# A change to a kernel

A Trainium2 kernel in raw Bass. Each change is traced through the code before it is run; then its result is given, and at the end why.

## The inputs

From the reference program:

~~~python
kernel_name = 'mk_adaln_d1_jaxref_r4_f38356'
_drawn_inputs = setup_inputs
def setup_inputs(seed: int=0):
    np.random.seed(seed)
    _w = jnp.asarray
    def _L0_attn_setup():
        import jax, jax.numpy as jnp
        import numpy as np
        HEADS = 16
        DIM_HEAD = 64
        SCALE = DIM_HEAD ** (-0.5)
        key = jax.random.key(seed)
        k1, k2, k3 = jax.random.split(key, 3)
        B, N, D = (4, 1024, 256)
        inner = HEADS * DIM_HEAD
        x = jax.random.normal(k1, (B, N, D), dtype=jnp.float32)
        w_qkv = jax.random.normal(k2, (D, 3 * inner), dtype=jnp.float32) * D ** (-0.5)
        w_out = jax.random.normal(k3, (inner, D), dtype=jnp.float32) * inner ** (-0.5)
        b_out = jnp.zeros((D,), dtype=jnp.float32)
        return {'x': x, 'w_qkv': w_qkv, 'w_out': w_out, 'b_out': b_out}
    _L0_attn_in = _L0_attn_setup()
    def _L0_ffn_setup():
        import jax, jax.numpy as jnp
        import numpy as np
        B, S, F, E, K = (4, 256, 256, 8, 2)
        H = 4 * F
        key = jax.random.key(seed)
        ks = jax.random.split(key, 7)
        def xavier(k, shape):
            fan_in, fan_out = (shape[-2], shape[-1])
            scale = jnp.sqrt(6.0 / (fan_in + fan_out))
            return jax.random.uniform(k, shape, jnp.float32, -scale, scale)
        return {'x': jax.random.normal(ks[0], (B, S, F), jnp.float32), 'Wg': xavier(ks[1], (F, E)), 'bg': jnp.zeros((E,), jnp.float32), 'W1': xavier(ks[2], (E, F, H)), 'b1': jnp.zeros((E, H), jnp.float32), 'W2': xavier(ks[3], (E, H, F)), 'b2': jnp.zeros((E, F), jnp.float32)}
    _L0_ffn_in = _L0_ffn_setup()
    _L0_c = _w((lambda *s: np.random.randn(*s).astype(np.float32) * 0.05)(1, 256))
    _L0_wmod = _w((lambda *s: np.random.randn(*s).astype(np.float32) * 0.05)(256, 6 * 256) * 256 ** (-0.5))
    _d = {'L0_attn_x': _L0_attn_in['x'], 'L0_attn_w_qkv': _L0_attn_in['w_qkv'], 'L0_attn_w_out': _L0_attn_in['w_out'], 'L0_attn_b_out': _L0_attn_in['b_out'], 'L0_ffn_Wg': _L0_ffn_in['Wg'], 'L0_ffn_bg': _L0_ffn_in['bg'], 'L0_ffn_W1': _L0_ffn_in['W1'], 'L0_ffn_b1': _L0_ffn_in['b1'], 'L0_ffn_W2': _L0_ffn_in['W2'], 'L0_ffn_b2': _L0_ffn_in['b2'], 'L0_c': _L0_c, 'L0_wmod': _L0_wmod}
    _x0 = _d['L0_attn_x']
    _d['L0_attn_x'] = jax.random.normal(jax.random.fold_in(jax.random.key(seed), 1), (1, 4096, 256), dtype=_x0.dtype)
    del _x0
    return _d
def setup_inputs(seed=0):
    import zlib
    import numpy as np
    out = dict(_drawn_inputs(seed))
    spreads = {'L0_attn_b_out': (0.0, 0.32),
     'L0_ffn_bg': (0.0, 0.504),
     'L0_ffn_b1': (0.0, 0.512),
     'L0_ffn_b2': (0.0, 0.417)}
    factors = {}
    for name, (base, spread) in spreads.items():
        noise = np.random.default_rng([zlib.crc32(name.encode()), seed]).standard_normal(out[name].shape)
        drawn = base * np.exp(spread * noise) if base else spread * noise
        out[name] = jnp.asarray(drawn.astype(out[name].dtype))
    for name, factor in factors.items():
        out[name] = (out[name] * factor).astype(out[name].dtype)
    return out
~~~

## The kernel

This version passes the check below. Parts that the changes do not touch are left out, as marked.

~~~python
from contextlib import ExitStack
import concourse.bass as bass
from concourse import mybir
F32 = mybir.dt.float32
F32R = mybir.dt.float32r
BF16 = mybir.dt.bfloat16
F16 = mybir.dt.float16
I32 = mybir.dt.int32
ALU = mybir.AluOpType
ACT = mybir.ActivationFunctionType
AX = mybir.AxisListType.X
P = 128
N = 4096
D = 256
C = D // P
# ... lines 16 to 18 left out
TILES = N // P
HALF = N // 2
WHOLE = 12582912.0
ST = 4
SBN = TILES // ST
STOK = ST * P
E = 8
FH = 1024
M = FH // P
GT = 16
GROUPS = TILES // GT
PAIRS = TILES // 2
# ... lines 31 to 33 left out
HB = 3
# ... lines 35 to 38 left out
META = E + 2
# ... lines 40 to 45 left out
def bc(ap, axis, shape):
    return ap.unsqueeze(axis).to_broadcast(shape)
class Link:
    def __init__(self, eng, sem):
        self.eng, self.sem, self.base, self.n = eng, sem, 0, 0
    def link(self, ins):
        self.n += 1
        ins.then_inc(self.sem, 1)
        self.eng.wait_ge(self.sem, self.base + self.n)
# ... lines 55 to 67 left out
def adaln_block(nc, x, w_qkv, w_out, b_out, Wg, bg, W1, b1, W2, b2, cvec, wmod, out):
    ctx = ExitStack()
    with ctx:
        def sb(name, shape, dt, stack=ctx, side=None):
            return stack.enter_context(nc.sbuf_tensor(name, shape, dt, side=side))
        def sem(name):
            return ctx.enter_context(nc.semaphore(name))
        ps = ctx.enter_context(nc.psum_tensor("ps", [P, 8, 512], F32))
        ident = sb("ident", [P, P], F32)
        before_bf = sb("before_bf", [P, P], BF16)
        ones_bf = sb("ones_bf", [P, P], BF16)
        lane = sb("lane", [P, E], F32)
        list_start = sb("list_start", [P, E], F32)
        list_next = sb("list_next", [P, E], F32)
# ... lines 82 to 85 left out
        silu_b = sb("silu_b", [P, C, P], F32)
        modc = sb("modc", [P, 4, C], F32)
        shift_b = sb("shift_b", [P, C, P], F32)
        gates = sb("gates", [P, 2, D], F32)
        bo_bc = sb("bo_bc", [P, D], F32)
        wg_raw = sb("wg_raw", [P, C, E], F32)
        wg_mod = sb("wg_mod", [P, C, E], F32)
# ... lines 93 to 102 left out
        tick = sb("tick", [P, 1], F32)
        gid = sb("gid", [P, BI], I32)
# ... lines 105 to 119 stand in the diff
        xn = sb("xn", [P, ST, D], F32, a_stack)
        ctx_n = xn.rearrange("p t (a e) -> p (t a) e", e=P)
        ln_s = sb("ln_s", [P, TILES, 6], F32, a_stack)
        ln_a = sb("ln_a", [P, TILES, 2], F32, a_stack)
        ln_v = sb("ln_v", [P, TILES], F32, a_stack)
        ln_i = sb("ln_i", [P, TILES], I32, a_stack)
        ln_t = sb("ln_t", [P, TILES], F32, a_stack)
        ln_r = sb("ln_r", [P, TILES], F32, a_stack)
        ln_b = sb("ln_b", [P, TILES], F32, a_stack)
        h_gap = sb("h_gap", [P, 32], F32, a_stack)
        h_q = sb("h_q", [P, HB, 2, C, STOK], F32R, a_stack)
# ... lines 131 to 148 left out
        w1_hi = [sb("w1_hi0", [P, C, FH], F32R, b_stack)]
        w1_lo = [sb("w1_lo0", [P, C, FH], F32R, b_stack)]
        w2_hi = [sb("w2_hi0", [P, M, D], F32R, b_stack)]
        w2_lo = [sb("w2_lo0", [P, M, D], F32R, b_stack)]
        w1_raw = sb("w1_raw", [P, C, FH], F32, b_stack)
        w2_raw = sb("w2_raw", [P, M, D], F32, b_stack)
        listed = sb("listed", [P, BI, ROW], F32, b_stack)
# ... lines 156 to 167 stand in the diff
        rest = sb("rest", [P, GT, E], F32, bb_stack)
        pick = sb("pick", [P, 2, GT, E], F32, bb_stack)
        chosen_bf = sb("chosen_bf", [P, GROUPS, GT + 1, E], BF16, bb_stack)
        red = sb("red", [P, GT], F32, bb_stack)
        total = sb("total", [P, GT], F32, bb_stack)
        spot = sb("spot", [P, GT, E], F32, bb_stack)
# ... lines 174 to 178 left out
        meta = sb("meta", [P, TILES, META], F32, bb_stack)
# ... lines 180 to 219 left out
        s_bgr = sem("s_bgr")
# ... lines 221 to 229 left out
        s_x = [sem(f"s_xin{i}") for i in range(SBN)]
        s_kev = sem("s_kev")
        s_gate = sem("s_gate")
        s_ln = sem("s_ln")
        s_xn = sem("s_xn")
        s_xt = sem("s_xt")
        s_hhi = sem("s_hhi")
        s_hlo = sem("s_hlo")
        s_hlo0 = sem("s_hlo0")
# ... lines 239 to 252 left out
        s_ctxn = sem("s_ctxn")
# ... lines 254 to 256 left out
        s_fold = sem("s_fold")
        s_foldr = sem("s_foldr")
        s_at = sem("s_at")
        s_x1 = sem("s_x1")
        s_xo = [sem(f"s_xo{i}") for i in range(CHUNKS)]
# ... lines 262 to 270 stand in the diff
        s_rk = sem("s_rk")
        s_spot = sem("s_spot")
# ... lines 273 to 287 left out
        s_whi = sem("s_whi")
        s_wlo = sem("s_wlo")
# ... lines 290 to 310 left out
        s_dve = sem("s_dve")
# ... lines 312 to 318 left out
        KT, TR, CX = 4, 6, 7
        LN_OF = (0, 1, 1, 2, 2, 3, 3, 3)
# ... lines 321 to 329 stand in the diff
        x_t = x.rearrange("a (t p) d -> p (a t) d", p=P)
        out_t = out[0:N, :].rearrange("(t p) d -> p t d", p=P)
        def xt_bank(s, c):
            return (TR, CX)[c] if s == 1 else 2 + c if s == 0 else c
# ... lines 334 to 344 left out
        def after(eng, sem_, count):
            if count > 0:
                eng.wait_ge(sem_, count)
# ... lines 348 to 364 left out
        def _(sp):
# ... lines 366 to 410 left out
            for c in range(CHUNKS):
                store_x1(c)
                store_rows(c)
                if c == GCH + 1:
                    sp.wait_ge(s_wlo, 1)
# ... lines 416 to 428 left out
        def _(pool):
            pool.memset(ident[:, :], 0.0).then_inc(s_pool, 1)
            pool.memset(before_bf[:, :], 1.0).then_inc(s_pool, 1)
# ... lines 432 to 436 left out
            pool.memset(ones_bf[:, :], 1.0).then_inc(s_const, 1)
# ... lines 438 to 445 left out
            def w_low_k(c):
                pool.wait_ge(s_whqk, 2 * C + c + 1)
                pool.tensor_tensor(wqk_lo[:, c, HD:2 * HD], wqk_raw[:, c, HD:2 * HD], wqk_hi[:, c, HD:2 * HD].bitcast(F32), ALU.subtract).then_inc(s_wlk, 1)
            pool.wait_ge(s_hlo0, C)
# ... lines 450 to 457 stand in the diff
                split = s == SBN - 1 and i == ST - 1
                for half in range(2) if split else (None,):
                    hs = slice(half * J, (half + 1) * J) if split else slice(0, 2 * J)
                    ins = pool.tensor_tensor(q_n[:, s % 2, i, :].rearrange("p (h d) -> p h d", d=DH)[:, hs, :],
# ... lines 462 to 472 stand in the diff
                    for c in range(C):
# ... lines 474 to 488 stand in the diff
                      allow_small_or_imprecise_dtypes=True).then_inc(s_iota, 1)
            pool.iota(iota_hi[:, :], pattern=[[1, E * COLS]], base=0, channel_multiplier=0,
                      allow_small_or_imprecise_dtypes=True).then_inc(s_iota, 1)
            pool.iota(place_of[:, :, :], pattern=[[0, E], [P, COLS]], base=0, channel_multiplier=1,
# ... lines 493 to 505 stand in the diff
            pool.wait_ge(s_idxr, 1)
# ... lines 507 to 533 left out
            def scatter(gv, size):
                for i in range(size):
                    pool.wait_ge(s_y, gv * 3 + (i + 1 + THREE))
                    pool.sem_inc(s_turn_pool, 1)
                    pool.indirect_dma_start(out[:, :], bass.IndirectOffsetOnAxis(ap=y_id[:, i:i + 1], axis=0),
                                            y[:, i if size == 3 else BI + i, :], None, compute_op=ALU.add).then_inc(s_added, 16)
# ... lines 540 to 574 left out
        def _(act):
            act.sem_inc(s_gelu, FOUR)
            def h_hi(s, c):
                act.wait_ge(s_xt, s * C + (c + 1))
                if c == 0 and s >= HB:
                    act.wait_ge(s_kt, (s - HB + 1) * J)
                    after(act, s_hlo, (s - HB) * C)
                bank = xt_bank(s, c)
                hi = act.activation(h_q[:, s % HB, 0, c, :], ps[:, bank, :], ACT.Identity, bias=modc[:, 0, c:c + 1],
                                    scale=modc[:, 1, c:c + 1])
# ... lines 585 to 592 stand in the diff
                    after(act, s_xt, s * C)
                for t in tiles:
                    n = s * ST + t
                    last = act.activation(xn[:, t, :], x_all[:, n, :], ACT.Identity, bias=ln_b[:, n:n + 1], scale=ln_r[:, n:n + 1])
                if ST - 1 in tiles:
                    last.then_inc(s_xn, 1)
            def q_e(s, i):
                act.wait_ge(s_qs, s * ST + (i + 1))
                act.activation(q_exp[:, i % 2, :], q_exp[:, i % 2, :], ACT.Exp, scale=SCALE).then_inc(s_qe, 1)
            def k_ev(n):
                act.wait_ge(s_kT, n + 1)
                after(act, s_ctx, n - KR + 1)
                act.activation(k_tok[:, n % KR, :, :].rearrange("p t e -> p (t e)"), ps[:, TR, :], ACT.Copy).then_inc(s_kev, 1)
            def k_e(n):
# ... lines 607 to 609 left out
                act.activation(k_exp[:, n % 2, :], ps[:, KT + n % 2, :], ACT.Exp, bias=k_low[:, s % 2, j, 0:1]).then_inc(s_ke, 1)
                after(act, s_acc, n - 2 * J + 1)
                act.activation(k_alpha[:, s % 2, j:j + 1], k_low[:, 1 - s % 2, j, 0:1], ACT.Exp, scale=-1.0,
                               bias=k_low[:, s % 2, j, 0:1]).then_inc(s_al, 1)
            act.wait_ge(s_cTc, 1)
            act.activation(silu_t[:, :], silu_c[:, :], ACT.Exp, scale=-1.0).then_inc(s_silu_e, 1)
            def w_high(half, c):
                col = slice(half * 512, (half + 1) * 512)
                act.activation(wqk_hi[:, c, col], wqk_raw[:, c, col], ACT.Copy).then_inc(s_whqk, 1)
# ... lines 619 to 623 left out
            w_high(1, 0)
            w_high(1, 1)
# ... lines 626 to 631 stand in the diff
            q_e(0, 0)
            norm_x(1)
            q_e(0, 1)
            act.wait_ge(s_mod, 2)
            act.activation(gate_raw[:, :, :].rearrange("p k d -> p (k d)"), ps[:, MG, :], ACT.Copy).then_inc(s_modg, 1)
# ... lines 637 to 639 left out
            def wv_half(half):
                act.wait_ge(s_wvT, half + 1)
                act.activation(wvT[:, 4 * half:4 * half + 4, :].rearrange("p j f -> p (j f)"),
                               ps[:, 2 * half:2 * half + 2, :].rearrange("p b f -> p (b f)"), ACT.Copy).then_inc(s_wvTc, 1)
# ... lines 644 to 672 left out
            for b in range(4):
                act.wait_ge(s_cw, b + 1)
                act.activation(cw[:, 2 * b:2 * b + 2, :].rearrange("p j d -> p (j d)"), ps[:, b, :], ACT.Copy).then_inc(s_cwc, 1)
            def w_part(par, n):
                if n < 2:
                    act.activation(w1_hi[par][:, n, :], w1_raw[:, n, :], ACT.Copy).then_inc(s_whi, 1)
# ... lines 679 to 688 stand in the diff
            def lo_hot(c, ks=range(2)):
                g, cc = divmod(c, GCH)
                act.wait_ge(s_lohi, g + 1)
                after(act, s_idx, c - GCH + 1)
                for k in ks:
                    for i in range(CH):
                        act.activation(at_lo[:, cc, k, i, :], iota_lo[:, :], ACT.Abs, scale=-1.0, bias=spot_lo[:, g, k, cc * CH + i:cc * CH + i + 1]).then_inc(s_abs, 1)
# ... lines 696 to 718 stand in the diff
            lo_hot(CHUNKS - 1, range(1))
            act.wait_ge(s_const, CONSTS)
# ... lines 721 to 724 left out
            def block_full(n, units):
                act.wait_ge(s_bt, n + BI)
                for c in range(C):
                    act.activation(xT_full[:, c, 0:units * P], ps[:, XTB + c, 0:units * P], ACT.Identity,
                                   bias=modc[:, 2, c:c + 1], scale=modc[:, 3, c:c + 1]).then_inc(s_bfull, 1)
            for i in range(BI):
                act.wait_ge(s_bt, i + 1)
                for c in range(C):
                    act.activation(xT_full[:, c, i * P:(i + 1) * P], ps[:, XT0[i] + c, 0:P], ACT.Identity,
                                   bias=modc[:, 2, c:c + 1], scale=modc[:, 3, c:c + 1]).then_inc(s_bfull, 1)
            w = block_counter(act, "w_act")
            def expert(e, par, three, two, last):
                def rows_block(size, parts):
                    T = size * P
                    gv = now(act, g)
                    if parts:
                        act.wait_ge(s_wlo, now(act, w) + ONE)
# ... lines 742 to 745 left out
                    for k in range(M // 2):
# ... lines 747 to 753 left out
                        act.activation(hid_hi[:, m, 0:T], hid[:, m, 0:T], ACT.Copy).then_inc(s_hidhi, 1)
# ... lines 755 to 767 left out
        def _(dve):
# ... lines 769 to 800 left out
            def ln_shift(sbs):
                r = slice(sbs[0] * ST, (sbs[-1] + 1) * ST)
                dve.scalar_tensor_tensor(ln_b[:, r], ln_a[:, r, 0], -1.0, ln_r[:, r], ALU.mult, ALU.mult).then_inc(s_ln, 1)
# ... lines 804 to 808 left out
            def q_a(s, i):
# ... lines 810 to 815 left out
                dve.tensor_tensor(q_exp[:, i % 2, :].rearrange("p (h d) -> p h d", d=DH), q,
                                  bc(q_max[:, i % 2, :], 2, [P, 2 * J, DH]), ALU.subtract).then_inc(s_qs, 1)
# ... lines 818 to 821 left out
            def w_low(n):
                dve.wait_ge(s_whqk, n + 1)
                col = slice((n // C) * 512, (n // C + 1) * 512)
# ... lines 825 to 832 stand in the diff
            dve.wait_ge(s_silu_e, 1)
            link(dve.tensor_scalar(silu_t[:, :], silu_t[:, :], 1.0, None, ALU.add))
            link(dve.reciprocal(silu_t[:, :], silu_t[:, :]))
            link(dve.tensor_tensor(silu_c[:, :], silu_c[:, :], silu_t[:, :], ALU.mult))
            dve.tensor_copy(silu_b[:, :, :], bc(silu_c[:, :], 2, [P, C, P])).then_inc(s_silu, 1)
# ... lines 838 to 844 left out
            dve.tensor_scalar(modc[:, 1, :], modc[:, 1, :], 1.0, None, ALU.add).then_inc(s_modr, 1)
# ... lines 846 to 856 left out
            dve.tensor_copy(modc[:, 2:4, :].rearrange("p k c -> p (k c)"), ps[:, MB, 0:2 * C]).then_inc(s_modc, 1)
            q_a(0, 2)
            q_b(0, 1)
            dve.wait_ge(s_const, CONSTS)
            def gate_mod():
# ... lines 862 to 867 stand in the diff
                dve.wait_ge(s_modg, 1)
                dve.tensor_scalar(gate_s[:, :, :], gate_raw[:, :, :], 0.0, 2.0, ALU.is_ge, ALU.mult)
                link(dve.tensor_scalar(gate_m[:, :, :], gate_raw[:, :, :], -1.0, None, ALU.mult))
                link(dve.tensor_tensor(gate_m[:, :, :], gate_m[:, :, :], gate_raw[:, :, :], ALU.max))
            def gate_sign():
# ... lines 873 to 875 left out
                dve.tensor_tensor(bo_bc[:, :], bo_bc[:, :], gates[:, 0, :], ALU.mult).then_inc(s_gate, 1)
# ... lines 877 to 916 left out
            def ctx_norm(first_j, end_j):
# ... lines 918 to 925 left out
                last.then_inc(s_ctxn, 1)
            for n in range(KN):
# ... lines 928 to 947 left out
                if s == SBN - 1 and j == 4:
                    dve.wait_ge(s_xt, SBN * C)
# ... lines 950 to 954 left out
            acc(KN - 2)
            acc(KN - 1)
# ... lines 957 to 968 stand in the diff
            def stats(q):
                for t in (2 * q, 2 * q + 1):
                    last = dve.bn_stats(bn_s[:, t, :], x_all[:, t, :])
                last.then_inc(s_stat, 1)
            def gathered(q):
                dve.wait_ge(s_stat, q + 1)
                for t in (2 * q, 2 * q + 1):
                    last = dve.bn_aggr(bn_a[:, t, :], bn_s[:, t, :])
# ... lines 977 to 984 stand in the diff
                    if q % (GT // 2) > 1:
                        gathered(q - 2)
            def spread(g):
                dve.wait_ge(s_x1, (g + 1) * GT)
# ... lines 989 to 992 left out
            def root(g):
                r = slice(g * GT, (g + 1) * GT)
                link(dve.tensor_scalar(bn_v[:, r], bn_a[:, r, 1], EPS, None, ALU.add))
                inverse_root(meta[:, r, E], bn_v[:, r], bn_i[:, r], bn_t[:, r])
                dve.scalar_tensor_tensor(meta[:, r, E + 1], bn_a[:, r, 0], -1.0, meta[:, r, E], ALU.mult, ALU.mult)
# ... lines 998 to 1006 stand in the diff
                dve.wait_ge(s_lgs, g + 1)
            def first(g):
                link(dve.scalar_tensor_tensor(cand[:, :, :], logit[:, :, :], 0.0, bc(lane[:, :], 1, shape), ALU.is_equal, ALU.mult))
# ... lines 1010 to 1013 left out
            def second(g):
# ... lines 1015 to 1018 left out
                dve.tensor_tensor(chosen_bf[:, g, 0:GT, :], pick[:, 0, :, :], pick[:, 1, :, :], ALU.add).then_inc(s_ch, 1)
                dve.wait_ge(s_ch, g + 1)
            def weigh(g):
# ... lines 1022 to 1025 left out
                link(dve.tensor_reduce(red[:, :], cand[:, :, :], AX, ALU.add))
                link(dve.scalar_tensor_tensor(red[:, :], total[:, :], 1e-8, red[:, :], ALU.mult, ALU.add))
                link(dve.reciprocal(red[:, :], red[:, :]))
# ... lines 1029 to 1037 stand in the diff
                link(dve.tensor_scalar(spot_hi[:, g, :, :], spot_t[:, :, :], WHOLE, WHOLE, ALU.add, ALU.subtract))
                dve.scalar_tensor_tensor(spot_lo[:, g, :, :], spot_hi[:, g, :, :], -float(P), spot_k[:, :, :], ALU.mult, ALU.add).then_inc(s_lohi, 1)
# ... lines 1040 to 1059 left out
            def lo_hot(c, k):
                g, cc = divmod(c, GCH)
                after(dve, s_idx, c - GCH + 1)
# ... lines 1063 to 1069 stand in the diff
                if q == 8:
                    spread(0)
# ... lines 1072 to 1151 left out
            def expert(e, par, three, two, last_expert):
# ... lines 1153 to 1158 left out
                def rows_block(size, parts):
# ... lines 1160 to 1181 left out
                    def rows_out(i):
                        dve.wait_ge(s_f2, gv * 3 + (i + 1 + THREE))
                        bank = Y2 if i == 2 else Y0 + i
# ... lines 1185 to 1209 left out
        def _(pe):
# ... lines 1211 to 1230 left out
            def q_mm(s, i, halves=(0, 1)):
                n = s * ST + i
                if 0 in halves:
                    if i == 0:
                        after(pe, s_hlo, s * C)
                    if i == 2 and 1 <= s < SBN - 1:
                        pe.wait_ge(s_hhi, (s + 2) * C)
# ... lines 1238 to 1254 left out
            for half, h_low, c, w_low in steps:
                if h_low:
                    pe.wait_ge(s_hlo0, c + 1)
                else:
                    pe.wait_ge(s_hhi, c + 1)
                    pe.wait_ge(s_wlqk, half * C + c + 1)
                w = (wqk_hi, wqk_lo)[w_low]
# ... lines 1262 to 1267 stand in the diff
            pe.wait_ge(s_modr, 1)
            modulation(MB, (3, 4))
# ... lines 1270 to 1286 left out
            def k_T(n):
                pe.wait_ge(s_ke, n + 1)
                if n == 0:
                    pe.wait_ge(s_hhi, 2 * C)
# ... lines 1291 to 1294 left out
            def c_mm(n):
# ... lines 1296 to 1300 left out
                if n == LAST + J // 2:
                    pe.wait_ge(s_qn, TILES)
# ... lines 1303 to 1313 left out
            for n in range(KN):
# ... lines 1315 to 1329 left out
                if s == SBN - 1 and j in (5, 6):
                    half = j - 5
                    if half == 0:
                        pe.wait_ge(s_qs, TILES)
# ... lines 1334 to 1339 left out
            def out_weights(js):
                for j in js:
                    pe.wait_ge(s_ctxn, 1 if j < EARLY else 2 if j < DONE else 3)
# ... lines 1343 to 1354 left out
            pe.wait_ge(s_kev, KN)
            for c in range(C):
# ... lines 1357 to 1363 stand in the diff
            pe.wait_ge(s_const, 4)
# ... lines 1365 to 1401 stand in the diff
                cc = c % GCH
                final = c == CHUNKS - 1
                for n, k in enumerate((1, 0) if final else (0, 1)):
# ... lines 1405 to 1408 left out
                    pe.wait_ge(s_hiD, c * 2 + n + 1)
                    for i in range(CH):
# ... lines 1411 to 1426 stand in the diff
            for c in range(2, CHUNKS):
                index(c)
# ... lines 1429 to 1445 left out
            def expert(e, par, three, two, last_expert):
# ... lines 1447 to 1461 left out
                def second(gv, size, i, chunks):
                    bank = Y2 if i == 2 else Y0 + i
# ... lines 1464 to 1521 left out
~~~

## The check

Each version is built for the chip and then run in the instruction-level simulator with its race detector on. The run must end, and the outputs must be finite and agree with the reference within bounds. A version can fail by a data race, a semaphore race, a deadlock, NaN or inf, wrong values, a read of memory that it has not written, or a refusal by the build. The simulator fills memory that was never written with NaN and refuses most reads of bytes that still belong to an earlier tile.

## Change 1, to the kernel above

~~~diff
--- before.py
+++ after.py
@@ -105,15 +105,17 @@
         y_w = sb("y_w", [P, BI, E], F32)
         y_next = sb("y_next", [P, BI, E], F32)
         y_id = sb("y_id", [P, BI], I32)
+        ln_dev = sb("ln_dev", [P, 2 * TILES], F32)
         k_sum = sb("k_sum", [P, J], F32)
         k_rec = sb("k_rec", [P, J], F32)
         ab_stack = ExitStack()
         x_all = sb("x_all", [P, TILES, D], F32, ab_stack, "right")
-        h_all = sb("h_all", [P, C, N], F32, ab_stack, "right")
+        xn_all = sb("xn_all", [P, C, N], F32, ab_stack, "right")
         a_stack = ExitStack()
         ctx_acc = sb("ctx_acc", [P, J, DH], F32, a_stack)
         wvT = sb("wvT", [P, J, D], F32, a_stack)
         gate_raw, gate_s, gate_m = (wvT[:, 2 * i:2 * i + 2, :] for i in range(3))
+        h_tmp = [wvT[:, 2 * i:2 * i + 2, :].rearrange("p a d -> p (a d)") for i in (2, 3)]
         wout_sb = sb("wout_sb", [P, J, D], F32, a_stack)
         wqk_hi = sb("wqk_hi", [P, C, 2 * HD], F32R, a_stack)
         wqk_lo = sb("wqk_lo", [P, C, 2 * HD], F32R, a_stack)
@@ -156,12 +158,19 @@
         pad = sb("pad", [P, BI, ROW], F32, b_stack)
         bb_stack = ExitStack()
         fold = sb("fold", [P, C, D], F32, bb_stack)
+        foldx = sb("foldx", [P, C, D + 2 * E], F32, bb_stack)
+        gate_w = foldx[:, :, D + E:D + 2 * E]
+        foldT = sb("foldT", [P, C * C, P], F32, bb_stack)
+        const_row = sb("const_row", [P, D], F32, bb_stack)
+        const_T = sb("const_T", [P, C, P], F32, bb_stack)
+        const_lg = sb("const_lg", [P, E], F32, bb_stack)
+        raw_lg = sb("raw_lg", [P, TILES, 2 * E], F32, bb_stack)
+        sum_lg = sb("sum_lg", [P, GT, E], F32, bb_stack)
         bn_s = sb("bn_s", [P, TILES, 6], F32, bb_stack)
         bn_a = sb("bn_a", [P, TILES, 2], F32, bb_stack)
         bn_v = sb("bn_v", [P, TILES], F32, bb_stack)
         bn_i = sb("bn_i", [P, TILES], I32, bb_stack)
         bn_t = sb("bn_t", [P, TILES], F32, bb_stack)
-        x1T = sb("x1T", [P, 2, 2 * D], F32, bb_stack)
         logit = sb("logit", [P, GT, E], F32, bb_stack)
         probs = sb("probs", [P, GT, E], F32, bb_stack)
         cand = sb("cand", [P, GT, E], F32, bb_stack)
@@ -262,9 +271,22 @@
         s_bo = sem("s_bo")
         s_xr = sem("s_xr")
         s_wts = sem("s_wts")
-        s_rT = sem("s_rT")
-        s_rTc = sem("s_rTc")
+        s_raw0 = sem("s_raw0")
+        s_htmp = sem("s_htmp")
+        s_dev = sem("s_dev")
+        s_foldc = sem("s_foldc")
+        s_crow_p = sem("s_crow_p")
+        s_crow = sem("s_crow")
+        s_foldT = sem("s_foldT")
+        s_foldTc = sem("s_foldTc")
+        s_crowT = sem("s_crowT")
+        s_crowTc = sem("s_crowTc")
+        s_fw = sem("s_fw")
+        s_fwc = sem("s_fwc")
+        s_late = sem("s_late")
         s_lg = sem("s_lg")
+        s_comb = sem("s_comb")
+        s_sum = sem("s_sum")
         s_lgs = sem("s_lgs")
         s_pe = sem("s_pe")
         s_ch = sem("s_ch")
@@ -321,9 +343,10 @@
         KN = SBN * J
         LAST = KN - J
         EARLY, DONE = J - 4, J - 2
-        AT, IX, RT, LG = 0, 3, 4, 6
+        AT, RK, IX = 0, 6, 7
         AHEAD = 3
-        RK0 = GT * E
+        LATE = 2
+        FT, FW, CR = 6, 6, 7
         MA, MB, MG, MW = 4, 5, 4, 6
         XTB, Y0, Y2 = 4, 6, 3
         XT0 = (4, 6, 0)
@@ -450,8 +473,13 @@
             for c in range(C):
                 w_low_k(c)
             def h_lo(s, c):
+                n = (s - 1) * C + c
                 pool.wait_ge(s_hhi, s * C + (c + 1))
-                pool.tensor_tensor(h_q[:, s % HB, 1, c, :], h_all[:, c, s * STOK:(s + 1) * STOK], h_q[:, s % HB, 0, c, :].bitcast(F32), ALU.subtract).then_inc(s_hlo, 1)
+                after(pool, s_hlo, n)
+                pool.tensor_scalar(h_tmp[1], xn_all[:, c, s * STOK:(s + 1) * STOK], modc[:, 1, c:c + 1], modc[:, 0, c:c + 1],
+                                   ALU.mult, ALU.add).then_inc(s_htmp, 1)
+                pool.wait_ge(s_htmp, n + 1)
+                pool.tensor_tensor(h_q[:, s % HB, 1, c, :], h_tmp[1], h_q[:, s % HB, 0, c, :].bitcast(F32), ALU.subtract).then_inc(s_hlo, 1)
             def q_norm(s, i):
                 pool.wait_ge(s_qr, s * ST + (i + 1))
                 after(pool, s_ctx, (s - 1) * J)
@@ -462,11 +490,6 @@
                                              q_exp[:, i % 2, :].rearrange("p (h d) -> p h d", d=DH)[:, hs, :],
                                              bc(q_rec[:, i % 2, hs], 2, [P, hs.stop - hs.start, DH]), ALU.mult)
                     ins.then_inc(s_qh if half == 0 else s_qn, 1)
-            def add_bias(s):
-                pool.wait_ge(s_gate, 1)
-                pool.wait_ge(s_xn, s + 1)
-                rows = x_all[:, s * ST:(s + 1) * ST, :]
-                pool.tensor_tensor(rows, rows, bc(bo_bc[:, :], 1, [P, ST, D]), ALU.add).then_inc(s_bo, 1)
             for s in range(-1, SBN - 1):
                 q_norm(s + 1, 0)
                 if s + 2 < SBN:
@@ -474,15 +497,13 @@
                         h_lo(s + 2, c)
                 for i in range(1, ST):
                     q_norm(s + 1, i)
-                    if s >= 2 and i == ST - 1:
-                        add_bias(s - 2)
-            pool.wait_ge(s_ctxn, 3)
-            for s in range(SBN - 3, SBN):
-                add_bias(s)
+                if s == 3:
+                    pool.wait_ge(s_ln, LN_OF[SBN - 1] + 1)
+                    pool.tensor_tensor(ln_dev[:, 0:TILES], ln_v[:, :], ln_r[:, :], ALU.mult).then_inc(s_dev, 1)
             pool.wait_ge(s_ctx, KN)
             pool.wait_ge(s_acc, KN)
             pool.wait_ge(s_al, KN)
-            pool.wait_ge(s_fold, 1)
+            pool.wait_ge(s_fold, C)
             pool.iota(token_of[:, :], pattern=[[P, TILES]], base=-HALF, channel_multiplier=1,
                       allow_small_or_imprecise_dtypes=True).then_inc(s_iota, 1)
             pool.iota(iota_lo[:, :], pattern=[[1, P]], base=0, channel_multiplier=0,
@@ -493,13 +514,45 @@
                       allow_small_or_imprecise_dtypes=True).then_inc(s_iota, 1)
             pool.iota(pad_row[:, :].rearrange("p (a b) -> p a b", b=BI), pattern=[[0, E * COLS // BI + 1], [P, BI]], base=HALF,
                       channel_multiplier=1, allow_small_or_imprecise_dtypes=True).then_inc(s_iota, 1)
-            pool.wait_ge(s_whi, 2)
-            pool.tensor_tensor(w1_lo[0][:, :, :], w1_raw[:, :, :], w1_hi[0][:, :, :].bitcast(F32), ALU.subtract)
-            pool.wait_ge(s_whi, 4)
-            pool.tensor_tensor(w2_lo[0][:, :, :], w2_raw[:, :, :], w2_hi[0][:, :, :].bitcast(F32), ALU.subtract).then_inc(s_wlo, 1)
+            pool.wait_ge(s_crow, 1)
+            pool.wait_ge(s_xn, SBN)
+            def add_row(q):
+                rows = x_all[:, 2 * q:2 * q + 2, :]
+                pool.tensor_tensor(rows, rows, bc(const_row[:, :], 1, [P, 2, D]), ALU.add).then_inc(s_bo, 1)
+            def w1_low(c):
+                pool.wait_ge(s_whi, c + 1)
+                return pool.tensor_tensor(w1_lo[0][:, c, :], w1_raw[:, c, :], w1_hi[0][:, c, :].bitcast(F32), ALU.subtract)
+            def w2_low(half):
+                pool.wait_ge(s_whi, C + half + 1)
+                m = slice(half * 4, half * 4 + 4)
+                return pool.tensor_tensor(w2_lo[0][:, m, :], w2_raw[:, m, :], w2_hi[0][:, m, :].bitcast(F32), ALU.subtract)
+            def gate_sums(g):
+                r = slice(g * GT, (g + 1) * GT)
+                pool.wait_ge(s_lg, (g + 1) * GT // 2)
+                pool.wait_ge(s_dev, 1)
+                after(pool, s_lgs, g)
+                pool.tensor_tensor(sum_lg[:, :, :], raw_lg[:, r, E:2 * E], bc(ln_dev[:, r], 2, [P, GT, E]), ALU.mult).then_inc(s_comb, 1)
+                pool.wait_ge(s_comb, g * 2 + 1)
+                pool.tensor_tensor(sum_lg[:, :, :], sum_lg[:, :, :], raw_lg[:, r, 0:E], ALU.add).then_inc(s_comb, 1)
+                pool.wait_ge(s_comb, g * 2 + 2)
+                pool.tensor_tensor(sum_lg[:, :, :], sum_lg[:, :, :], bc(const_lg[:, :], 1, [P, GT, E]), ALU.add).then_inc(s_sum, 1)
+            for q in range(4):
+                add_row(q)
+            for n in range(4):
+                add_row(4 + 2 * n)
+                if n < C:
+                    w1_low(n)
+                else:
+                    last = w2_low(n - C)
+                add_row(5 + 2 * n)
+            last.then_inc(s_wlo, 1)
+            for q in range(12, PAIRS):
+                add_row(q)
+            gate_sums(0)
             pool.wait_ge(s_pad, 1)
             for i in range(BI):
                 pool.dma_start(out[N + i * P:N + (i + 1) * P, :], pad[:, i, 0:D]).then_inc(s_added, 16)
+            gate_sums(1)
             for c in range(CHUNKS):
                 pool.wait_ge(s_xo[c], 16)
             pool.wait_ge(s_xr, 16 * (BI + CHUNKS + GROUPS))
@@ -585,8 +638,7 @@
                 if s == 0:
                     hi.then_inc(s_hhi, 1)
                     return
-                act.activation(h_all[:, c, s * STOK:(s + 1) * STOK], ps[:, bank, :], ACT.Identity, bias=modc[:, 0, c:c + 1],
-                               scale=modc[:, 1, c:c + 1]).then_inc(s_hhi, 1)
+                act.activation(xn_all[:, c, s * STOK:(s + 1) * STOK], ps[:, bank, :], ACT.Copy).then_inc(s_hhi, 1)
             def norm_x(s, tiles=range(ST)):
                 if 0 in tiles:
                     act.wait_ge(s_ln, LN_OF[s] + 1)
@@ -626,6 +678,8 @@
             act.wait_ge(s_modr, 1)
             for c in range(C):
                 h_hi(0, c)
+            for c in range(C):
+                act.activation(xn_all[:, c, 0:STOK], ps[:, xt_bank(0, c), :], ACT.Copy).then_inc(s_raw0, 1)
             act.wait_ge(s_wk, 16)
             for c in range(C):
                 act.activation(wqk_hi[:, c, HD:2 * HD], wqk_raw[:, c, HD:2 * HD], ACT.Copy).then_inc(s_whqk, 1)
@@ -679,10 +733,10 @@
                 else:
                     m = slice((n - 2) * 4, (n - 2) * 4 + 4)
                     act.activation(w2_hi[par][:, m, :], w2_raw[:, m, :], ACT.Copy).then_inc(s_whi, 1)
-            def copy_T(q):
-                act.wait_ge(s_rT, q + 1)
-                after(act, s_lg, q - 1)
-                act.activation(x1T[:, q % 2, :], ps[:, RT + q % 2, :], ACT.Copy).then_inc(s_rTc, 1)
+            def gate_part(q):
+                act.wait_ge(s_x1, 2 * q + 2)
+                b = AT + 2 * (q % AHEAD)
+                act.activation(raw_lg[:, 2 * q:2 * q + 2, :], ps[:, b:b + 2, D:D + 2 * E], ACT.Copy).then_inc(s_lg, 1)
             def soft(g):
                 act.wait_ge(s_lgs, g + 1)
                 act.activation(probs[:, :, :], logit[:, :, :], ACT.Exp).then_inc(s_pe, 1)
@@ -696,23 +750,35 @@
                 act.wait_ge(s_abs, (c * 2 + len(ks)) * CH)
                 one = at_lo[:, cc, 0:len(ks), :, :].rearrange("p k i c -> p (k i c)")
                 act.activation(one, one, ACT.Relu, scale=-1.0, bias=1.0).then_inc(s_loA, 1)
+            for c in range(C):
+                act.wait_ge(s_fold, c + 1)
+                act.activation(fold[:, c, :], ps[:, 4 + c, 0:D], ACT.Copy).then_inc(s_foldc, 1)
+            act.wait_ge(s_foldT, 1)
+            act.activation(foldT[:, :, :].rearrange("p a d -> p (a d)"), ps[:, FT, :], ACT.Copy).then_inc(s_foldTc, 1)
+            act.wait_ge(s_crowT, 1)
+            act.activation(const_T[:, :, :].rearrange("p a d -> p (a d)"), ps[:, CR, D:2 * D], ACT.Copy).then_inc(s_crowTc, 1)
+            act.wait_ge(s_fw, 1)
+            act.activation(foldx[:, :, D:D + E], ps[:, FW, 0:C * E].rearrange("p (c e) -> p c e", e=E), ACT.Copy).then_inc(s_fwc, 1)
+            act.activation(const_lg[:, :], ps[:, FW, C * E:(C + 1) * E], ACT.Copy).then_inc(s_fwc, 1)
+            act.wait_ge(s_late, 1)
+            act.activation(raw_lg[:, 0:2 * LATE, :].rearrange("p t e -> p (t e)"), ps[:, CR, 0:4 * LATE * E], ACT.Copy).then_inc(s_lg, LATE)
             act.wait_ge(s_const, CONSTS)
             act.wait_ge(s_iota, IOTAS)
-            for q in range(PAIRS):
-                copy_T(q)
-                if 2 <= q < 6:
-                    if q == 2:
+            for q in range(LATE, PAIRS):
+                if q < LATE + 4:
+                    if q == LATE:
                         act.wait_ge(s_w1raw, 16)
-                    if q == 4:
+                    if q == LATE + 2:
                         act.wait_ge(s_w2raw, 16)
-                    w_part(0, q - 2)
-                if q == 9:
+                    w_part(0, q - LATE)
+                gate_part(q)
+                if q == 10:
                     soft(0)
                 if q == 14:
                     lo_hot(0)
             lo_hot(1)
+            lo_hot(2)
             soft(1)
-            lo_hot(2)
             lo_hot(3)
             for c in range(GCH, CHUNKS - 1):
                 lo_hot(c)
@@ -825,8 +891,8 @@
                 dve.tensor_tensor(wqk_lo[:, n % C, col], wqk_raw[:, n % C, col], wqk_hi[:, n % C, col].bitcast(F32), ALU.subtract).then_inc(s_wlqk, 1)
             def h_0(c):
                 dve.wait_ge(s_hhi, c + 1)
-                link(dve.tensor_scalar(h_all[:, c, 0:STOK], ps[:, xt_bank(0, c), :], modc[:, 1, c:c + 1], modc[:, 0, c:c + 1], ALU.mult, ALU.add))
-                dve.tensor_tensor(h_q[:, 0, 1, c, :], h_all[:, c, 0:STOK], h_q[:, 0, 0, c, :].bitcast(F32), ALU.subtract).then_inc(s_hlo0, 1)
+                link(dve.tensor_scalar(h_tmp[c], ps[:, xt_bank(0, c), :], modc[:, 1, c:c + 1], modc[:, 0, c:c + 1], ALU.mult, ALU.add))
+                dve.tensor_tensor(h_q[:, 0, 1, c, :], h_tmp[c], h_q[:, 0, 0, c, :].bitcast(F32), ALU.subtract).then_inc(s_hlo0, 1)
             dve.wait_ge(s_cT, 1)
             dve.tensor_copy(b1_col[:, :, :].rearrange("p e m -> p (e m)"), ps[:, 0, 64:128])
             dve.tensor_copy(silu_c[:, :], ps[:, 0, 0:C]).then_inc(s_cTc, 1)
@@ -862,6 +928,7 @@
                 dve.wait_ge(s_modc, 1)
                 link(dve.tensor_scalar(modc[:, 3, :], modc[:, 3, :], 1.0, None, ALU.add))
                 dve.tensor_copy(shift_b[:, :, :], bc(modc[:, 2, :], 2, [P, C, P]))
+                dve.tensor_copy(silu_b[:, :, :], bc(modc[:, 0, :], 2, [P, C, P]))
                 dve.wait_ge(s_small, 48)
                 dve.tensor_tensor(wg_mod[:, :, :], wg_raw[:, :, :], bc(modc[:, 3, :], 2, [P, C, E]), ALU.mult).then_inc(s_wgm, 1)
             def gate_size():
@@ -957,12 +1024,16 @@
             ctx_norm(DONE, J)
             dve.wait_ge(s_kev, KN)
             dve.wait_ge(s_qn, TILES)
-            dve.wait_ge(s_fold, 1)
-            dve.tensor_tensor(fold[:, :, :], ps[:, 4:6, 0:D], bc(gates[:, 0, :], 1, [P, C, D]), ALU.mult).then_inc(s_foldr, 1)
+            for c in range(C):
+                dve.wait_ge(s_foldc, c + 1)
+                dve.scalar_tensor_tensor(foldx[:, c, 0:D], fold[:, c, :], modc[:, 1, c:c + 1], gates[:, 0, :], ALU.mult, ALU.mult).then_inc(s_foldr, 1)
             dve.wait_ge(s_bgp, 1)
             dve.tensor_tensor(bg_bc[:, :], bg_bc[:, :], ps[:, MW, 0:E], ALU.add)
             dve.wait_ge(s_wgm, 1)
-            dve.tensor_tensor(wg_mod[:, :, :], wg_mod[:, :, :], bc(ps[:, MW, E:2 * E], 1, [P, C, E]), ALU.subtract).then_inc(s_bgr, 1)
+            dve.tensor_tensor(gate_w, wg_mod[:, :, :], bc(ps[:, MW, E:2 * E], 1, [P, C, E]), ALU.subtract).then_inc(s_bgr, 1)
+            dve.wait_ge(s_crow_p, 1)
+            link(dve.tensor_tensor(const_row[:, :], ps[:, CR, 0:D], gates[:, 0, :], ALU.mult))
+            dve.tensor_tensor(const_row[:, :], const_row[:, :], bo_bc[:, :], ALU.add).then_inc(s_crow, 1)
             dve.wait_ge(s_bgr, 1)
             dve.memset(pad[:, :, :], 0.0).then_inc(s_pad, 1)
             dve.memset(chosen_bf[:, :, GT:GT + 1, :], 0.0)
@@ -977,8 +1048,9 @@
                 return last
             def residual(q):
                 dve.wait_ge(s_at, q + 1)
-                dve.tensor_tensor(x_all[:, 2 * q:2 * q + 2, :], ps[:, AT + q % 3, :].rearrange("p (i d) -> p i d", d=D),
-                                  x_all[:, 2 * q:2 * q + 2, :], ALU.add).then_inc(s_x1, 2)
+                dve.wait_ge(s_bo, q + 1)
+                b = AT + 2 * (q % AHEAD)
+                dve.tensor_tensor(x_all[:, 2 * q:2 * q + 2, :], ps[:, b:b + 2, 0:D], x_all[:, 2 * q:2 * q + 2, :], ALU.add).then_inc(s_x1, 2)
                 if q % (GT // 2):
                     dve.wait_ge(s_x1, 2 * q)
                     stats(q - 1)
@@ -998,9 +1070,8 @@
             shape = [P, GT, E]
             def scale(g):
                 r = slice(g * GT, (g + 1) * GT)
-                dve.wait_ge(s_lg, (g + 1) * GT // 2)
-                link(dve.tensor_tensor(logit[:, :, :], ps[:, LG + g, 0:GT * E].rearrange("p (t e) -> p t e", e=E),
-                                       bc(meta[:, r, E], 2, shape), ALU.mult))
+                dve.wait_ge(s_sum, g + 1)
+                link(dve.tensor_tensor(logit[:, :, :], sum_lg[:, :, :], bc(meta[:, r, E], 2, shape), ALU.mult))
                 link(dve.tensor_tensor(logit[:, :, :], logit[:, :, :], bc(bg_bc[:, :], 1, shape), ALU.add))
                 link(dve.tensor_reduce(red[:, :], logit[:, :, :], AX, ALU.max))
                 dve.tensor_tensor(logit[:, :, :], logit[:, :, :], bc(red[:, :], 2, shape), ALU.subtract).then_inc(s_lgs, 1)
@@ -1029,9 +1100,9 @@
                 dve.tensor_tensor(meta[:, r, 0:E], cand[:, :, :], bc(red[:, :], 2, shape), ALU.mult).then_inc(s_wts, 1)
             def place(g):
                 dve.wait_ge(s_rk, g + 1)
-                link(dve.tensor_tensor(spot[:, :, :], ps[:, LG + g, RK0:RK0 + GT * E].rearrange("p (t e) -> p t e", e=E),
+                link(dve.tensor_tensor(spot[:, :, :], ps[:, RK, 0:GT * E].rearrange("p (t e) -> p t e", e=E),
                                        bc(list_next[:, :], 1, shape), ALU.add))
-                link(dve.tensor_tensor(list_next[:, :], list_next[:, :], ps[:, LG + g, RK0 + GT * E:RK0 + (GT + 1) * E], ALU.add))
+                link(dve.tensor_tensor(list_next[:, :], list_next[:, :], ps[:, RK, GT * E:(GT + 1) * E], ALU.add))
                 link(dve.tensor_tensor(spot_e[:, :, :, :], bc(spot[:, :, :], 1, [P, 2, GT, E]), pick[:, :, :, :], ALU.mult))
                 link(dve.tensor_reduce(spot_k[:, :, :], spot_e[:, :, :, :], AX, ALU.add))
                 link(dve.tensor_scalar(spot_t[:, :, :], spot_k[:, :, :], 1.0 / P, -0.5 * (P - 1) / P, ALU.mult, ALU.add))
@@ -1063,7 +1134,6 @@
                 for i in range(CH):
                     last = dve.tensor_scalar(at_lo[:, cc, k, i, :], iota_lo[:, :], spot_lo[:, g, k, cc * CH + i:cc * CH + i + 1], None, ALU.is_equal)
                 last.then_inc(s_loD, 1)
-            dve.wait_ge(s_bo, SBN)
             dve.wait_ge(s_const, CONSTS)
             for q in range(PAIRS):
                 residual(q)
@@ -1262,6 +1332,7 @@
                 last = pe.matmul(ps[:, half, :], h_q[:, 0, h_low, c, 0:P], w[:, c, half * 512:(half + 1) * 512],
                                  start=(h_low, c, w_low) == (0, 0, 0), stop=(h_low, c) == (1, C - 1))
             last.then_inc(s_q, 1)
+            pe.wait_ge(s_raw0, C)
             q_mm(0, 1)
             q_mm(0, 2)
             pe.wait_ge(s_wmod[1], 16)
@@ -1357,7 +1428,7 @@
                 for j in range(J):
                     pe.wait_ge(s_cwc, j // 2 + 1)
                     last = pe.matmul(ps[:, 4 + c, 0:D], wvT[:, j, c * P:(c + 1) * P], cw[:, j, :], start=j == 0, stop=j == J - 1)
-            last.then_inc(s_fold, 1)
+                last.then_inc(s_fold, 1)
             pe.wait_ge(s_wgm, 1)
             for c in range(C):
                 pe.matmul(ps[:, MW, 0:E], shift_b[:, c, :], wg_raw[:, c, :], start=c == 0, stop=c == C - 1)
@@ -1365,37 +1436,52 @@
             for c in range(C):
                 last = pe.matmul(ps[:, MW, E:2 * E], mean_w[:, :], wg_mod[:, c, :], start=c == 0, stop=c == C - 1)
             last.then_inc(s_bgp, 1)
-            pe.wait_ge(s_foldr, 1)
+            pe.wait_ge(s_foldc, C)
+            for c in range(C):
+                last = pe.matmul(ps[:, CR, 0:D], silu_b[:, c, :], fold[:, c, :], start=c == 0, stop=c == C - 1)
+            last.then_inc(s_crow_p, 1)
             def attend(q):
-                after(pe, s_x1, 2 * q - 4)
+                wide_ = D if q < LATE else D + 2 * E
+                if q >= AHEAD:
+                    pe.wait_ge(s_x1, 2 * (q - AHEAD) + 2)
+                if q >= AHEAD + LATE:
+                    pe.wait_ge(s_lg, q - AHEAD + 1)
                 for i in range(2):
                     t = 2 * q + i
                     for c in range(C):
-                        last = pe.matmul(ps[:, AT + q % 3, i * D:(i + 1) * D], h_all[:, c, t * P:(t + 1) * P], fold[:, c, :],
+                        last = pe.matmul(ps[:, AT + 2 * (q % AHEAD) + i, 0:wide_], xn_all[:, c, t * P:(t + 1) * P], foldx[:, c, 0:wide_],
                                          start=c == 0, stop=c == C - 1)
                 last.then_inc(s_at, 1)
-            def rows_T(q):
-                pe.wait_ge(s_x1, 2 * q + 2)
-                after(pe, s_rTc, q - 1)
-                for i in range(2):
+            def fold_T():
+                pe.wait_ge(s_bgr, 1)
+                for c in range(C):
+                    for d in range(C):
+                        last = pe.transpose(ps[:, FT, (c * C + d) * P:(c * C + d + 1) * P], foldx[:, c, d * P:(d + 1) * P], ident[:, :])
+                last.then_inc(s_foldT, 1)
+                pe.wait_ge(s_crow, 1)
+                for d in range(C):
+                    last = pe.transpose(ps[:, CR, D + d * P:D + (d + 1) * P], const_row[:, d * P:(d + 1) * P], ident[:, :])
+                last.then_inc(s_crowT, 1)
+            def fold_gate():
+                pe.wait_ge(s_foldTc, 1)
+                for c in range(C):
+                    for d in range(C):
+                        pe.matmul(ps[:, FW, c * E:(c + 1) * E], foldT[:, c * C + d, :], gate_w[:, d, :], start=d == 0, stop=d == C - 1)
+                pe.wait_ge(s_crowTc, 1)
+                for d in range(C):
+                    last = pe.matmul(ps[:, FW, C * E:(C + 1) * E], const_T[:, d, :], gate_w[:, d, :], start=d == 0, stop=d == C - 1)
+                last.then_inc(s_fw, 1)
+            def late_gates():
+                for t in range(2 * LATE):
                     for c in range(C):
-                        last = pe.transpose(ps[:, RT + q % 2, i * D + c * P:i * D + (c + 1) * P],
-                                            x_all[:, 2 * q + i, c * P:(c + 1) * P], ident[:, :])
-                last.then_inc(s_rT, 1)
-            def logits(q):
-                g, n = divmod(q, GT // 2)
-                pe.wait_ge(s_rTc, q + 1)
-                for i in range(2):
-                    for c in range(C):
-                        last = pe.matmul(ps[:, LG + g, (2 * n + i) * E:(2 * n + i + 1) * E],
-                                         x1T[:, q % 2, i * D + c * P:i * D + (c + 1) * P], wg_mod[:, c, :],
+                        last = pe.matmul(ps[:, CR, t * 2 * E:(t + 1) * 2 * E], xn_all[:, c, t * P:(t + 1) * P], foldx[:, c, D:D + 2 * E],
                                          start=c == 0, stop=c == C - 1)
-                last.then_inc(s_lg, 1)
+                last.then_inc(s_late, 1)
             def ranks(g):
                 pe.wait_ge(s_ch, g + 1)
-                pe.matmul(ps[:, LG + g, RK0:RK0 + (GT + 1) * E], before_bf[:, :], chosen_bf[:, g, :, :], start=True, stop=False)
+                pe.matmul(ps[:, RK, 0:(GT + 1) * E], before_bf[:, :], chosen_bf[:, g, :, :], start=True, stop=False)
                 for i in range(GT):
-                    last = pe.matmul(ps[:, LG + g, RK0 + (i + 1) * E:RK0 + (GT + 1) * E], ones_bf[:, :],
+                    last = pe.matmul(ps[:, RK, (i + 1) * E:(GT + 1) * E], ones_bf[:, :],
                                      bc(chosen_bf[:, g, i, :], 1, [P, GT - i, E]), start=False, stop=i == GT - 1)
                 last.then_inc(s_rk, 1)
             def index(c):
@@ -1411,16 +1497,19 @@
                         last = pe.matmul(ps[:, IX, 0:E * COLS], at_lo[:, cc, k, i, :], at_hi[:, cc, k, i, :],
                                          start=c == 0 and n == 0 and i == 0, stop=final and n == 1 and i == CH - 1)
                 last.then_inc(s_idx, 1)
-            for q in range(AHEAD):
+            pe.wait_ge(s_foldr, C)
+            attend(0)
+            fold_T()
+            attend(1)
+            fold_gate()
+            pe.wait_ge(s_fwc, C)
+            attend(2)
+            late_gates()
+            for q in range(AHEAD, PAIRS):
                 attend(q)
-            pe.wait_ge(s_bgr, 1)
-            for q in range(PAIRS):
-                rows_T(q)
-                if q + AHEAD < PAIRS:
-                    attend(q + AHEAD)
-                logits(q)
-                if q == 10:
+                if q == PAIRS - 2:
                     ranks(0)
+            pe.wait_ge(s_lg, LATE)
             index(0)
             index(1)
             ranks(1)
~~~

### Trace

1. Hunks in order.
- SBUF: adds `ln_dev`; `h_all` becomes `xn_all`; `h_tmp` aliases `wvT[:, 4:6]` and `wvT[:, 6:8]`; adds `foldx`, `gate_w`, `foldT`, `const_row`, `const_T`, `const_lg`, `raw_lg`, `sum_lg`; drops `x1T`.
- Thirteen further semaphores and `s_comb`, `s_sum`; banks AT=0 (0 to 5), RK=6, IX=7, FT=FW=6, CR=7.
- Pool: `h_lo` via `h_tmp[1]`; `add_bias` removed; `ln_dev` write; `add_row`, `gate_sums`.
- ACT: raw copies into `xn_all`; `gate_part`; fold copies; `soft(0)` at q=10.
- DVE: `h_0` via `h_tmp`; `silu_b` rewritten; `foldx`, `const_row`; `residual` waits `s_bo`; `scale` waits `s_sum`; `place` reads bank 6.
- PE: `s_raw0` wait; `s_fold` per c; new `attend`, `fold_T`, `fold_gate`, `late_gates`; `ranks(0)` at q=14.

2. Sizes: TILES=32, SBN=8, PAIRS=16, GT=16, C=2, E=8. `wvT[:, 4*half:4*half+4]` for two halves gives J=8. `h_tmp` is 2×256=512=STOK columns, matching the bank. `attend` writes 272 columns per bank, under 512. `late_gates` fills 4×16=64 columns, equal to `4*LATE*E`. New SBUF: foldx 2176, foldT 2048, const_row 1024, const_T 1024, raw_lg 2048, sum_lg 512, const_lg 32, ln_dev 256, less x1T 4096, about 5 KiB more; the total cannot be formed from the printed lines.

3. Bank `xt_bank(0,c)`=2+c now has a second ACT read beside the DVE read. ACT order: `h_hi(0,0)` (reads bank 2, `hi.then_inc(s_hhi, 1)`), `h_hi(0,1)` (bank 3, s_hhi=2), then the new Copy of bank 2, then the Copy of bank 3. DVE `h_0(c)` begins with `dve.wait_ge(s_hhi, c + 1)` and reads `ps[:, xt_bank(0, c), :]`. Does anything order the ACT Copy against the DVE read? The copies follow the `h_hi` loop directly in the diff with no wait on `s_hlo0` or `s_dve`. The DVE read waits only on `s_hhi`; `s_raw0` is waited on only by PE. So `h_0(0)` may read bank 2 once s_hhi=1, while ACT reads bank 2 two instructions later; `h_0(1)` reads bank 3 once s_hhi=2, exactly when ACT issues the copies of banks 2 and 3. The Trainium skill, PSUM — Partial Sum Buffer, states that two engines on one bank and quadrant collide, a ScalarE read against a VectorE read included. Before the change the `s_hhi` wait put the DVE read after the only ACT read of that bank. Now the pair is unordered on every schedule: a PSUM bank conflict, early in the run. The call site of `h_0` is left out, but a wait on `s_raw0` there would have appeared in the diff, as the semaphore is new.

4. `h_tmp[0]` is `wvT[:, 4:6]`, the same bytes as `gate_m` (i=2). `h_0(0)` writes and reads it on DVE; `gate_size` writes `gate_m` later on DVE after `dve.wait_ge(s_modg, 1)`. That chain runs ACT `s_mod`≥2, from PE, which passed `pe.wait_ge(s_hlo0, c + 1)`; the reuse is ordered through it provided `s_mod` is raised after those steps, in lines left out.

5. `h_tmp[1]` is `wvT[:, 6:8]`. DVE uses it in `h_0(1)`; Pool starts after `pool.wait_ge(s_hlo0, C)`, which closes that handover. In `h_lo`: s=1,c=0 gives n=0; `s_htmp`≥1; s_hlo becomes 1. s=1,c=1: n=1, `after(pool, s_hlo, 1)` guards the overwrite. Last: s=7,c=1, n=13, `s_htmp`≥14. Counts agree. ACT `wv_half(1)` writes `wvT[:, 4:8]` after `s_wvT`≥2, raised by PE at s=7, j=6. PE passed `after(pe, s_hlo, s * C)`=14 in `q_mm(7, 0)` if that call comes earlier, as `pe.wait_ge(s_qs, TILES)` at j=5 implies; the last Pool read is then behind the write.

6. `silu_b` rewrite in `gate_mod`: PE reads `silu_b` in the gate modulation into MG. `dve.wait_ge(s_modc, 1)` covers `modulation(MB, (3, 4))`, through the PSUM copy. The gate modulation into MG signals `s_mod`=2, and on DVE `s_modg` is waited on only in `gate_size`. Whether `gate_mod` is called after that is in lines left out. The later PE read follows `pe.wait_ge(s_wgm, 1)`, raised by a later DVE instruction, so that read is ordered.

7. `ln_dev`: Pool waits `s_ln`≥LN_OF[7]+1=4 and writes columns 0:32; `gate_sums` reads 0:16 and 16:32 after `s_dev`≥1. All read columns are written. `ln_v × ln_r` gives the deviation if `ln_v` keeps variance plus epsilon. The mean term drops out because `gate_w` is centred.

8. Banks 4, 5 and 6 at the fold. ACT copies bank 4+c after `s_fold`≥c+1 while PE writes the other bank. `fold_T` writes bank 6=MW after `s_bgr`≥1, raised by the last DVE read of MW. `fold_gate` rewrites bank 6 after `s_foldTc`. `attend(2)` writes banks 4 and 5 after `s_foldc`≥2. Each reuse has its wait.

9. Bank 7. PE writes 0:256 (`s_crow_p`); DVE reads, then `s_crow`; PE transposes into 256:512 after `s_crow`; ACT reads after `s_crowT`; `late_gates` follows `pe.wait_ge(s_crowTc, 1)`. `index(0)` follows `pe.wait_ge(s_lg, LATE)`. In `late_gates` each group closes before the next `start`, so the cleared bits do no harm. `pe.wait_ge(s_fwc, C)` waits for both ACT copies before columns 256:264 of `foldx` are read.

10. Banks 0 to 5 in the loop. q=2: banks 4,5; PE `s_at`=3, DVE `residual(2)` waits `s_at`≥3 and `s_bo`≥3, raises s_x1 to 6; `gate_part(2)` waits s_x1≥6, so ACT reads after DVE, s_lg=3. `attend(3)` waits s_x1≥2; `attend(5)` waits s_x1≥6 and s_lg≥3; `attend(15)` waits s_x1≥26 and s_lg≥13. s_lg ends at 2+14=16, the count `gate_sums(1)` wants. `.then_inc(s_lg, LATE)` jumps from 0 to 2 and the lowest wait is 2, so no wait falls inside the jump.

11. Deadlock? Pool `add_row(4)`, then `w1_low(0)` waits s_whi≥1; ACT issues `w_part(0,0)` before `gate_part(2)`. `w2_low(1)` needs s_whi≥4, issued before `gate_part(5)`, after `gate_part(4)`, needing `s_bo`≥5, already given. `gate_sums(0)` needs s_lg≥8 (`gate_part(7)`) and comes after all 16 `add_row`. `soft(0)` at q=10 needs DVE `scale(0)`; `ranks(0)` follows `attend(14)`, which needs `gate_part(11)` and so `soft(0)`. The DVE positions of `scale(0)`, `second(0)` and `place(0)` are left out; if `place(0)` came before `residual(11)`, a cycle with `attend(14)` would form. That stays undecided.

12. Pool details. `last.then_inc(s_wlo, 1)` is applied to the final `w2_low`, once. `add_row` follows `s_crow`≥1 and `s_xn`≥8, which replaces the waits of `add_bias`. `gate_sums(1)` rewrites `sum_lg` after `s_lgs`≥1. Pool operands are all SBUF. `ranks(1)` rewrites bank 6 after `s_ch`≥2, which follows `place(0)` only if the unseen DVE order has it so.

13. Weighing. The unordered ACT Copy and DVE read of banks 2 and 3 (step 3) rests on printed lines, exists on every schedule and is met in the first superblock. The open points in steps 4, 6, 11 and 12 come later and are only possible. The forecast is a PSUM bank conflict reported as a data race; the remaining doubt is whether the detector counts a read against a read.

Verdict before the run: it fails with a data race (chance of passing: 27 in 100).

### Result

The version failed with a data race.

~~~text
PsumBankConflict: PSUM bank conflict (core 0): Activation READ(ps) and the earlier DVE READ(ps) both use PSUM bank 2, partitions 0-31, and nothing orders them: the earlier instruction is DVE instruction #35 and engine Activation is only synchronized with DVE instructions through #32.
Prior Instruction I-4010 : DVE TensorScalarPtr wait:S[s_hhi]>=1 out=[dt.float32@wvT_set+1024:[[2048, 128], [1, 512]]] in=[dt.float32@ps_set+1024:[[4096, 128], [1, 512]], dt.float32@modc_set+2:[[8, 128], [1, 1]], dt.float32@modc_set:[[8, 128], [1, 1]]] op0=AluOpType.mult reverse0=False op1=AluOpType.add reverse1=False apply_transpose=False is_tensor_scalar_addr=False is_scalar_tensor_tensor=False is_tensor_tensor_scan=False negate_second_output=False  update:S[s_dve]++1
Current Instruction I-2149 : ACT Activation out=[dt.float32@xn_all_set:[[8192, 128], [1, 512]]] in=[dt.float32@ps_set+1024:[[4096, 128], [1, 512]], 0, 1, 0] func=ActivationFunctionType.Copy  update:S[s_raw0]++1
~~~

## Trying a fix

Step 3 found this fault. In the message the ACT read is the `Copy` into `xn_all` that raises `s_raw0`, the DVE read is instruction #35, `h_0(0)` on bank 2, and ACT is synchronized only through #32. A repair must hold each copy behind `h_0(c)`; `s_hlo0` counts exactly that.

~~~diff
--- before.py
+++ after.py
@@ -680,4 +680,5 @@
                 h_hi(0, c)
             for c in range(C):
+                act.wait_ge(s_hlo0, c + 1)
                 act.activation(xn_all[:, c, 0:STOK], ps[:, xt_bank(0, c), :], ACT.Copy).then_inc(s_raw0, 1)
             act.wait_ge(s_wk, 16)
~~~

`s_hlo0` rises on the subtract that follows the linked PSUM read of `h_0(c)`, so each ACT copy comes after that read; `s_raw0` still holds PE back. `h_0` needs only `s_hhi`, raised before the new wait, so a cycle is unlikely. The `silu_b` rewrite in `gate_mod` against the gate modulation on PE, the left-out place of `place(0)` and the space total remain the doubts. Chance of passing: 66 in 100.

The patched version passed the check.

The run confirms that the added `act.wait_ge(s_hlo0, c + 1)` orders both `Copy` reads, so it cures the fault; the patched version was not run on a chip. Each copy now follows its own `h_0(c)`, though the copy of bank 2 may still run beside `h_0(1)` on bank 3, and the `wqk_hi` K copies now stand behind the waits too. The word "must" before the diff is too strict: `h_0(c)` could instead wait for `s_raw0` to reach `c + 1` before its read, which orders the pair the other way round. That no cycle forms rested partly on left-out lines, such as the call of `h_0`; the run ended. No other printed place needs mending.

## Why change 1 failed

The rule is in the Trainium skill, PSUM — Partial Sum Buffer: two engines must not access one bank and quadrant at once, even when both only read.

The VectorE read also stood in the earlier passing kernel. There `dve.wait_ge(s_hhi, c + 1)` put it after the `h_hi` read, and for superblock 0 no further ScalarE read of that bank followed in `h_hi`. A run on a chip would go wrong whenever the two reads overlap: that page reports error 1004 and wrong read data.

The trace in hindsight. Step 3 decided it. The result settles the doubt in step 13: the detector counts a read against a read. Steps 4, 6, 11 and 12 left points open that rest on left-out lines: where `s_mod` is raised, the `gate_mod` call, and the VectorE order around `place(0)`. Step 5 also leans on the unprinted place of `q_mm(7, 0)`, and its last clause turns the order round: the wait puts the write of `wvT` behind the last Pool read, not the read behind the write. The patched version leaves that code unchanged and passes, so none of those doubts fails the simulator check.

To carry over. When a change adds an access to a PSUM bank and quadrant that another engine also reads or writes, check that a semaphore wait, or a chain of them, orders the new access against that other one. A wait on the producer alone is not enough, because two reads of one bank and quadrant also collide.
